# Cross-attention, layer norms and a top-2 routed expert feed-forward with shared expert

A Trainium2 kernel in raw Bass, and a series of changes to it. Each change is traced through the code, then its result is given.

Each engine runs its own instruction stream in one `nc.Block()`, and counting semaphores order the streams. A host-side `plan` interleaves "ring" tasks (context transposes, per-head query products, block maxima, shifts), scores, value products, sums and output projections, and the Pool, Scalar, Vector and tensor streams walk the same list. The tensor engine fills alternating PSUM banks, Vector evacuates many of them as high and low `F32R` halves, Scalar takes exponentials of maximum-shifted scores, and Pool adds the probabilities for the softmax denominator. Row `C` of `ctxT_hi` holds ones and row `C` of `g_hi` the negated row maximum, so the score matmul applies the shift itself. After the attention residual, a second layer norm feeds a router that keeps the top two experts, and the expert products are accumulated per half of the tokens and stored.

## The inputs

The reference program's inputs, by name, type and shape:

~~~text
x: float32 [4, 256, 128]
ctx_768: float32 [4, 1601, 96]
L0_xattn_Wq: float32 [128, 512]
L0_xattn_Wk: float32 [96, 512]
L0_xattn_Wv: float32 [96, 512]
L0_xattn_Wo: float32 [512, 128]
L0_xattn_bo: float32 [128]
L0_ffn_router_w: float32 [128, 8]
L0_ffn_router_b: float32 [8]
L0_ffn_sw1: float32 [128, 256]
L0_ffn_sb1: float32 [256]
L0_ffn_sw2: float32 [256, 128]
L0_ffn_sb2: float32 [128]
L0_ffn_rw1: float32 [8, 128, 256]
L0_ffn_rb1: float32 [8, 256]
L0_ffn_rw2: float32 [8, 256, 128]
L0_ffn_rb2: float32 [8, 128]
~~~

## The kernel

This version passes the check below.

~~~python
from contextlib import ExitStack
import concourse.bass as bass
from concourse import mybir
P = 128
ALU = mybir.AluOpType
ACT = mybir.ActivationFunctionType
F32 = mybir.dt.float32
F32R = mybir.dt.float32r
AX = mybir.AxisListType
LN_EPS = 1e-5
def key_units(chunks):
    return [list(range(c, min(c + 2, chunks))) for c in range(0, chunks, 2)]
def plan(batches, pairs, chunks, heads_per_pair, tiles, blocks):
    n_units = len(key_units(chunks))
    groups = (chunks + 3) // 4
    tasks = []
    for b in range(batches):
        tasks += [("turn", b, g) for g in range(groups)]
        for p in range(pairs):
            tasks.append(("g", b, p))
            tasks += [("max", b, p, i, t, k) for i in range(heads_per_pair) for t in range(tiles)
                      for k in range(blocks)]
            tasks.append(("shift", b, p))
    last_of = {t: n + 1 for n, t in enumerate(tasks)}
    per_batch = len(tasks) // batches
    start = last_of[("shift", 0, 0)]
    per_pair = pairs * n_units
    out, done, held = [], 0, None
    for b in range(batches):
        for p in range(pairs):
            for u in range(n_units):
                s = b * per_pair + p * n_units + u + 1
                want = round(start + (len(tasks) - start) * s / ((batches - 1) * per_pair))
                want = max(min(want, per_batch * (b + 2)), last_of[("shift", b, p)])
                while done < min(want, len(tasks)):
                    out.append(("ring", tasks[done]))
                    done += 1
                if p == 0:
                    out += [("ring", ("v", b, c)) for c in key_units(chunks)[u]]
                out.append(("scores", (b, p, u)))
                if held:
                    out.append(("values", held))
                held = (b, p, u)
                if u == 2 and (b, p) != (0, 0):
                    q = b * pairs + p - 1
                    out.append(("sums", (q // pairs, q % pairs)))
                    if q % pairs == pairs - 1:
                        out.append(("project", q // pairs))
    out += [("values", held), ("sums", (batches - 1, pairs - 1)), ("project", batches - 1)]
    return out
def build(nc, x, ctx_768, Wq, Wk, Wv, Wo, bo, router_w, router_b, sw1, sb1, sw2, sb2, rw1, rb1, rw2, rb2, out):
    B, S, D = x.shape
    L, C = ctx_768.shape[1:]
    INNER = Wq.shape[1]
    E, _, H = rw1.shape
    DH = 64
    HEADS = INNER // DH
    PAIRS = HEADS // 2
    T = S // P
    NT = B * T
    FULL = L // P
    REST = L - FULL * P
    CH = FULL + 1
    UNITS = key_units(CH)
    NU = len(UNITS)
    ROWC = C
    BLOCKS = 4
    BW = -(-L // BLOCKS)
    BW += BW % 2
    SCALE = float(DH) ** -0.5
    NE = E + 1
    HK = H // P
    HALF = 512
    NHALF = B * S // HALF
    TH = HALF // P
    WLO = 32
    assert D == P and 2 * DH == P and 0 < REST <= P and C + 1 <= P
    steps = plan(B, PAIRS, CH, 2, T, BLOCKS)
    ring_tasks = [w for kind, w in steps if kind == "ring"]
    ring_no, k = {}, 0
    for kind, w in steps:
        if kind == "ring":
            ring_no[w] = k
            k += 1
        if kind == "project":
            for what in ("y", "yt", "xt"):
                ring_no[(what, w)] = k
                k += 1
    def unit_no(b, p, u):
        return (b * PAIRS + p) * NU + u
    with ExitStack() as ctx:
        def sb(name, shape, dt=F32):
            return ctx.enter_context(nc.sbuf_tensor(name, shape, dt))
        def sem(name):
            return ctx.enter_context(nc.semaphore(name))
        ident = sb("ident", [P, P])
        x_sb = sb("x_sb", [P, NT, D])
        x1 = sb("x1", [P, NT, D])
        selectf = x1[:].rearrange("p a b -> p (a b)")[:, 0:E * P].rearrange("p (e q) -> p e q", e=E)
        xn = sb("xn", [P, NT, D])
        stats = sb("stats", [P, NT, 6])
        mv = sb("mv", [P, NT, 2])
        veps = sb("veps", [P, NT])
        rstd = sb("rstd", [P, NT])
        neg_half = sb("neg_half", [P, NT])
        xnT_hi = sb("xnT_hi", [P, B * S], F32R)
        xnT_lo = sb("xnT_lo", [P, B * S], F32R)
        ctx_raw = sb("ctx_raw", [P, 2, CH, C])
        ctxT_hi = sb("ctxT_hi", [C + 1, 2, L], F32R)
        ctxT_lo = sb("ctxT_lo", [C, 2, L], F32R)
        v_sb = sb("v_sb", [P, CH, INNER])
        g_hi = sb("g_hi", [C + 1, 2, HEADS, S], F32R)
        g_lo = sb("g_lo", [C, 2, HEADS, S], F32R)
        early = sb("early", [P, 2, INNER])
        wq_sb = early[:, 0, :]
        wk_sb = early[0:C, 1, :]
        wv_sb = sb("wv_sb", [C, INNER])
        wv_hi = sb("wv_hi", [C, INNER], F32R)
        wv_lo = sb("wv_lo", [C, INNER], F32R)
        wqT = sb("wqT", [P, PAIRS, D])
        wkT = sb("wkT", [P, PAIRS, C])
        m_all = sb("m", [D, 2, HEADS, C], F32R)
        m_hi, m_lo = m_all[:, 0], m_all[:, 1]
        wo_sb = sb("wo_sb", [P, PAIRS, D])
        maxes = sb("maxes", [P, 2, 2 * T, BLOCKS])
        neg_max = sb("neg_max", [P, 2, 2 * T, C + 1])
        probs = sb("probs", [P, 4, 2, 2 * S])
        work = sb("work", [P, 2, 2 * PAIRS * S])
        psum_keys = work[:, 0, :].rearrange("p (a b c) -> p a b c", a=2, b=2)
        ones = sb("ones", [P, DH])
        rden = sb("rden", [P, 2, S])
        oT = work[:, 1, :].rearrange("p (a b c) -> p a b c", a=2, b=PAIRS)
        yT = sb("yT", [P, S])
        bias_rows = sb("bias_rows", [NE * HK + 1, P])
        biasT = sb("biasT", [P, NE * HK + 1])
        w1_sb = work[:].rearrange("p a b -> p (a b)")[:, 0:NE * H].rearrange("p (e h) -> p e h", e=NE)
        w1_hi = sb("w1_hi", [D, NE, H], F32R)
        w1_lo = sb("w1_lo", [D, NE, H], F32R)
        w2_sb = sb("w2_sb", [P, NE, HK, D])
        rw_sb = sb("rw_sb", [D, E])
        rw_hi = sb("rw_hi", [D, E], F32R)
        rw_lo = sb("rw_lo", [D, E], F32R)
        rb_sb = sb("rb_sb", [P, E])
        b2_rows = sb("b2_rows", [P, D])
        select = sb("select", [P, E, P], F32R)
        before = sb("before", [P, E, E])
        logit = sb("logit", [P, NT, E])
        lmax = sb("lmax", [P, NT])
        lexp = sb("lexp", [P, NT, E])
        lsum = sb("lsum", [P, NT])
        rprob = sb("rprob", [P, NT, E])
        raw = ctx_raw[:].rearrange("p a b c -> p (a b c)")
        beats = raw[:, 0:NT * E * E].rearrange("p (t e j) -> p t e j", e=E, j=E)
        ties = raw[:, NT * E * E:2 * NT * E * E].rearrange("p (t e j) -> p t e j", e=E, j=E)
        rank = sb("rank", [P, NT, E])
        weight = sb("weight", [P, NT, E])
        wrow = early[:].rearrange("p a b -> p (a b)").rearrange("p (t r) -> p t r", t=NT)
        wT = m_all[:].rearrange("p a h c -> p (a h c)")[:, 0:B * S]
        w_hi = sb("w_hi", [P, NT, E], F32R)
        outT = xn[:].rearrange("p (h t) d -> p h (t d)", h=NHALF)
        out_sb = x_sb
        hid = probs[:, 0:2, :, :].rearrange("p a b c -> p (a b) c")
        hid_w = probs[:, 2:4, :, :].rearrange("p a b c -> p (a b) c")
        ps = ctx.enter_context(nc.psum_tensor("ps", [P, 8, 512], F32))
        def s_bank(n, c):
            return ps[:, 2 * (n % 2) + c, :]
        def ring(k):
            return ps[:, 4 + k % 2, :]
        def o_bank(pair):
            return ps[:, 6 + pair % 2, :]
        s_wqk, s_x, s_wv = sem("loaded_wqk"), sem("loaded_x"), sem("loaded_wv")
        s_ctx = [sem(f"loaded_ctx{b}") for b in range(B)]
        s_wo, s_bias, s_w1, s_w2 = sem("loaded_wo"), sem("loaded_bias"), sem("loaded_w1"), sem("loaded_w2")
        s_rw, s_b2 = sem("loaded_router"), sem("loaded_b2")
        pool_done = sem("pool_done")
        consts_ready = sem("consts_ready")
        w_split = sem("w_split")
        rstd_ready = sem("rstd_ready")
        var_ready = sem("var_ready")
        dve_done = sem("dve_done")
        setup_filled = sem("setup_filled")
        setup_taken = sem("setup_taken")
        xn_ready = sem("xn_ready")
        ring_filled = sem("ring_filled")
        ring_taken = sem("ring_taken")
        max_ready = sem("max_ready")
        scores_ready = sem("scores_ready")
        probs_ready = sem("probs_ready")
        values_done = sem("values_done")
        summed = sem("summed")
        sums_ready = sem("sums_ready")
        o_ready = sem("o_ready")
        o_taken = sem("o_taken")
        router_filled, router_taken = sem("router_filled"), sem("router_taken")
        logit_ready, lexp_ready, w_ready = sem("logit_ready"), sem("lexp_ready"), sem("w_ready")
        wt_filled, wt_taken = sem("wt_filled"), sem("wt_taken")
        bcast_ready, bcast_used = sem("bcast_ready"), sem("bcast_used")
        h_ready, hid_ready, hidw_ready = sem("h_ready"), sem("hid_ready"), sem("hidw_ready")
        w2_done = sem("w2_done")
        outT_taken = sem("outT_taken")
        back_filled, out_ready, s_out = sem("back_filled"), sem("out_ready"), sem("stored")
        block = ctx.enter_context(nc.Block())
        items = [(h, e, k) for h in range(NHALF) for e in [E] + list(range(E)) for k in range(HK)]
        NI = len(items)
        @block.sync
        def _(sp):
            sp.dma_start(wq_sb[:], Wq).then_inc(s_wqk, 16)
            sp.dma_start(wk_sb[:], Wk).then_inc(s_wqk, 16)
            for b in range(B):
                if b >= 2:
                    sp.wait_ge(ring_taken, ring_no[("turn", b - 2, (CH + 3) // 4 - 1)] + 1)
                sp.dma_start(ctx_raw[:, b % 2, 0:FULL, :],
                             ctx_768[b, 0:FULL * P].rearrange("(p j) d -> p j d", j=FULL)).then_inc(s_ctx[b], 16)
                sp.dma_start(ctx_raw[0:REST, b % 2, FULL, :], ctx_768[b, FULL * P:L]).then_inc(s_ctx[b], 16)
                if b == 0:
                    sp.dma_start(wv_sb[:], Wv).then_inc(s_wv, 16)
                if b == 1:
                    sp.dma_start(wo_sb[:], Wo.rearrange("(c p) d -> p c d", p=P)).then_inc(s_wo, 16)
                    sp.dma_start(w2_sb[:, 0:E], rw2.rearrange("e (k p) d -> p e k d", p=P)).then_inc(s_w2, 16)
                    sp.dma_start(w2_sb[:, E], sw2.rearrange("(k p) d -> p k d", p=P)).then_inc(s_w2, 16)
            for h in range(NHALF):
                sp.wait_ge(out_ready, h + 1)
                bb = HALF // S
                sp.dma_start(out[h * bb:(h + 1) * bb].rearrange("b (p j) d -> p b (j d)", j=T),
                             out_sb[:, h * TH:(h + 1) * TH, :].rearrange("p (b j) d -> p b (j d)", j=T)
                             ).then_inc(s_out, 16)
            sp.wait_ge(s_out, 16 * NHALF)
        @block.gpsimd
        def _(pool):
            g = nc.gpsimd
            n = 0
            for ap, value in ((ident, 0.0), (neg_max, 0.0), (ones, 1.0), (selectf, 0.0), (b2_rows, 0.0),
                              (before, 1.0), (neg_half, -0.5)):
                g.memset(ap if ap is selectf else ap[:], value).then_inc(pool_done, 1)
                n += 1
            pool.wait_ge(pool_done, n)
            g.affine_select(out=ident[:], in_=ident[:], compare_op=ALU.not_equal, fill=1.0, base=0,
                            pattern=[[-1, P]], channel_multiplier=1).then_inc(consts_ready, 1)
            for n_sel, base in enumerate((0, -WLO)):
                g.affine_select(out=selectf, in_=selectf, compare_op=ALU.not_equal, fill=1.0, base=base,
                                pattern=[[-1, E], [0, P]], channel_multiplier=1).then_inc(pool_done, 1)
                n += 1
                pool.wait_ge(pool_done, n)
            g.tensor_copy(select[:], selectf).then_inc(consts_ready, 1)
            g.affine_select(out=before[:], in_=before[:], compare_op=ALU.is_gt, fill=0.0, base=0,
                            pattern=[[1, E], [-1, E]], channel_multiplier=0).then_inc(consts_ready, 1)
            pool.wait_ge(var_ready, 1)
            g.tensor_tensor(rstd[:], veps[:], neg_half[:], ALU.pow).then_inc(rstd_ready, 1)
            pool.wait_ge(s_wv, 16)
            g.tensor_copy(wv_hi[:], wv_sb[:]).then_inc(pool_done, 1)
            pool.wait_ge(pool_done, n + 1)
            g.tensor_tensor(wv_lo[:], wv_sb[:], wv_hi[:].bitcast(F32), ALU.subtract).then_inc(w_split, 1)
            pool.wait_ge(s_w1, 32)
            pool.wait_ge(s_rw, 32)
            g.tensor_copy(w1_hi[:], w1_sb[:]).then_inc(pool_done, 1)
            g.tensor_copy(rw_hi[:], rw_sb[:]).then_inc(pool_done, 1)
            pool.wait_ge(pool_done, n + 3)
            g.tensor_tensor(w1_lo[:], w1_sb[:], w1_hi[:].bitcast(F32), ALU.subtract).then_inc(w_split, 1)
            g.tensor_tensor(rw_lo[:], rw_sb[:], rw_hi[:].bitcast(F32), ALU.subtract).then_inc(w_split, 1)
            done = [n + 3]
            def then_own(ins):
                done[0] += 1
                ins.then_inc(pool_done, 1)
                pool.wait_ge(pool_done, done[0])
            pool.wait_ge(w_split, 3)
            for kind, w in steps:
                if kind == "project":
                    pool.wait_ge(var_ready, w + 2)
                    t = slice(w * T, w * T + T)
                    g.tensor_tensor(rstd[:, t], veps[:, t], neg_half[:, t], ALU.pow).then_inc(rstd_ready, 1)
                if kind != "scores":
                    continue
                b, p, u = w
                n, pair = unit_no(*w), b * PAIRS + p
                acc = psum_keys[:, pair % 2]
                pool.wait_ge(probs_ready, n + 1)
                pr = probs[:, n % 4]
                if u == 0:
                    continue
                if u == 1:
                    if pair >= 2:
                        pool.wait_ge(o_ready, pair - 1)
                    g.tensor_tensor(acc, probs[:, (n - 1) % 4], pr, ALU.add).then_inc(summed, 1)
                elif u < NU - 1:
                    g.tensor_tensor(acc, acc, pr, ALU.add).then_inc(summed, 1)
                pool.wait_ge(summed, pair * (NU - 1) + min(u, NU - 2) + 0)
                if u == NU - 1:
                    then_own(g.tensor_tensor(acc[:, 0], acc[:, 0], acc[:, 1], ALU.add))
                    g.tensor_tensor(acc[0:REST, 0], acc[0:REST, 0], pr[0:REST, 0], ALU.add).then_inc(summed, 1)
        @block.scalar
        def _(act):
            act.dma_start(x_sb[:].rearrange("p (b j) d -> p b (j d)", j=T),
                          x.rearrange("b (p j) d -> p b (j d)", j=T)).then_inc(s_x, 16)
            act.dma_start(bias_rows[0:E * HK], rb1.rearrange("e (k p) -> (e k) p", p=P)).then_inc(s_bias, 16)
            act.dma_start(bias_rows[E * HK:NE * HK], sb1.rearrange("(k p) -> k p", p=P)).then_inc(s_bias, 16)
            act.dma_start(bias_rows[NE * HK:NE * HK + 1], bo.rearrange("(k p) -> k p", p=P)).then_inc(s_bias, 16)
            act.dma_start(w1_sb[:, 0:E], rw1.rearrange("e d h -> d e h")).then_inc(s_w1, 16)
            act.dma_start(w1_sb[:, E], sw1).then_inc(s_w1, 16)
            act.dma_start(rw_sb[:], router_w).then_inc(s_rw, 16)
            act.dma_start(rb_sb[:], router_b.rearrange("(o e) -> o e", o=1).to_broadcast([P, E])).then_inc(s_rw, 16)
            act.wait_ge(pool_done, 7)
            act.dma_start(b2_rows[0:E], rb2).then_inc(s_b2, 16)
            act.dma_start(b2_rows[WLO:WLO + E], rb2).then_inc(s_b2, 16)
            act.dma_start(b2_rows[E:E + 1], sb2.rearrange("(o d) -> o d", o=1)).then_inc(s_b2, 16)
            for kind, w in steps:
                if kind != "scores":
                    continue
                n, u = unit_no(*w), w[2]
                act.wait_ge(scores_ready, n + 1)
                if n >= 4:
                    act.wait_ge(values_done, n - 3)
                    pair, uu = (n - 4) // NU, (n - 4) % NU
                    act.wait_ge(summed, pair * (NU - 1) + max(uu, 1))
                wide = len(UNITS[u])
                rows = P if wide == 2 else REST
                s = ps[0:rows, 2 * (n % 2):2 * (n % 2) + wide, :]
                nc.scalar.activation(probs[0:rows, n % 4, 0:wide, :], s, ACT.Exp,
                                     scale=SCALE).then_inc(probs_ready, 1)
            act.wait_ge(logit_ready, 1)
            nc.scalar.activation(lexp[:], logit[:], ACT.Exp).then_inc(lexp_ready, 1)
            for n, (h, e, k) in enumerate(items):
                act.wait_ge(h_ready, n + 1)
                if n >= 4:
                    if items[n - 4][1] == E:
                        act.wait_ge(w2_done, n - 3)
                    else:
                        act.wait_ge(hidw_ready, n - 3)
                c = e * HK + k
                nc.scalar.activation(hid[:, n % 4, :], ps[:, n % 4, :], ACT.Gelu,
                                     bias=biasT[:, c:c + 1]).then_inc(hid_ready, 1)
        @block.vector
        def _(dve):
            v = nc.vector
            count = [0]
            def then_own(ins):
                count[0] += 1
                ins.then_inc(dve_done, 1)
                dve.wait_ge(dve_done, count[0])
            def halves(hi, lo, src, signal):
                then_own(v.tensor_copy(hi, src))
                v.tensor_tensor(lo, src, hi.bitcast(F32), ALU.subtract).then_inc(signal, 1)
            def moments(src, tiles):
                for t in tiles:
                    ins = v.bn_stats(stats[:, t, :], src[:, t, :])
                then_own(ins)
                for t in tiles:
                    ins = v.bn_aggr(mv[:, t, :], stats[:, t, :])
                then_own(ins)
                ts = slice(tiles[0], tiles[-1] + 1)
                v.tensor_scalar(veps[:, ts], mv[:, ts, 1], LN_EPS, None, ALU.add).then_inc(var_ready, 1)
            def normal(src, tiles, round_no):
                dve.wait_ge(rstd_ready, round_no)
                for t in tiles:
                    ins = v.tensor_scalar(xn[:, t, :], src[:, t, :], mv[:, t, 0:1], rstd[:, t:t + 1],
                                          ALU.subtract, ALU.mult)
                ins.then_inc(xn_ready, 1)
            then_own(v.memset(ctxT_hi[C:C + 1, :, :].bitcast(F32), 1.0))
            dve.wait_ge(setup_filled, 1)
            v.tensor_copy(wqT[:], ps[:, 0, :].rearrange("p (c d) -> p c d", c=PAIRS)).then_inc(setup_taken, 1)
            dve.wait_ge(setup_filled, 2)
            v.tensor_copy(wkT[:], ps[:, 1, 0:PAIRS * C].rearrange("p (c d) -> p c d", c=PAIRS)
                          ).then_inc(setup_taken, 1)
            dve.wait_ge(s_x, 16)
            dve.wait_ge(pool_done, 7)
            moments(x_sb, range(NT))
            for i in range(2):
                dve.wait_ge(setup_filled, 3 + i)
                hs = slice(i, HEADS, 2)
                halves(m_hi[:, hs, :], m_lo[:, hs, :],
                       ps[:, 2 + i, 0:PAIRS * C].rearrange("p (h c) -> p h c", h=PAIRS), setup_taken)
            normal(x_sb, range(NT), 1)
            for i in range(2):
                dve.wait_ge(setup_filled, 5 + i)
                cs = slice(i * 512, (i + 1) * 512)
                halves(xnT_hi[:, cs], xnT_lo[:, cs], ps[:, 4 + i, :], setup_taken)
            dve.wait_ge(setup_filled, 7)
            v.tensor_copy(biasT[:], ps[:, 6, 0:NE * HK + 1]).then_inc(setup_taken, 1)
            for kind, w in steps:
                if kind == "ring":
                    k = ring_no[w]
                    src = ring(k)
                    dve.wait_ge(ring_filled, k + 1)
                    b = w[1]
                    if w[0] == "turn":
                        c0 = 4 * w[2] * P
                        c1 = min(c0 + 4 * P, L)
                        if w[2] == 0 and b >= 2:
                            dve.wait_ge(scores_ready, unit_no(b - 2, PAIRS - 1, NU - 1) + 1)
                        halves(ctxT_hi[0:C, b % 2, c0:c1], ctxT_lo[:, b % 2, c0:c1], src[0:C, 0:c1 - c0], ring_taken)
                    elif w[0] == "g":
                        hs = slice(2 * w[2], 2 * w[2] + 2)
                        gv = src[0:C, :].rearrange("p (h s) -> p h s", h=2)
                        halves(g_hi[0:C, b % 2, hs, :], g_lo[:, b % 2, hs, :], gv, ring_taken)
                    elif w[0] == "v":
                        c = w[2]
                        rows = P if c < FULL else REST
                        if b >= 1:
                            dve.wait_ge(values_done, unit_no(b - 1, PAIRS - 1, c // 2) + 1)
                        v.tensor_copy(v_sb[0:rows, c, :], src[0:rows, :]).then_inc(ring_taken, 1)
                    elif w[0] == "max":
                        _, b, p, i, t, blk = w
                        v.tensor_reduce(maxes[:, p % 2, i * T + t, blk:blk + 1], src[:, 0:BW], AX.X,
                                        ALU.max).then_inc(ring_taken, 1)
                        if (i, t, blk) == (1, T - 1, BLOCKS - 1):
                            dve.wait_ge(ring_taken, k + 1)
                            v.tensor_reduce(neg_max[:, p % 2, :, C], maxes[:, p % 2, :, :], AX.X, ALU.max,
                                            negate=True).then_inc(max_ready, 1)
                    elif w[0] == "shift":
                        p = w[2]
                        v.tensor_copy(g_hi[C:C + 1, b % 2, 2 * p:2 * p + 2, :],
                                      src[C:C + 1, :].rearrange("p (h s) -> p h s", h=2)).then_inc(ring_taken, 1)
                elif kind == "sums":
                    b, p = w
                    pair = b * PAIRS + p
                    dve.wait_ge(o_ready, pair + 1)
                    then_own(v.reciprocal(rden[:, pair % 2, :], o_bank(pair)[:, S:2 * S]))
                    v.tensor_tensor(oT[:, b % 2, p, :], o_bank(pair)[:, 0:S], rden[:, pair % 2, :],
                                    ALU.mult).then_inc(o_taken, 1)
                elif kind == "project":
                    b = w
                    tiles = range(b * T, (b + 1) * T)
                    k = ring_no[("y", b)]
                    dve.wait_ge(ring_filled, k + 1)
                    v.tensor_scalar(yT[:], ring(k)[:, 0:S], biasT[:, NE * HK:NE * HK + 1], None,
                                    ALU.add).then_inc(ring_taken, 1)
                    k = ring_no[("yt", b)]
                    dve.wait_ge(ring_filled, k + 1)
                    v.tensor_tensor(x1[:, b * T:(b + 1) * T, :],
                                    ring(k)[:, 0:T * D].rearrange("p (t d) -> p t d", t=T),
                                    x_sb[:, b * T:(b + 1) * T, :], ALU.add).then_inc(ring_taken, 1)
                    dve.wait_ge(ring_taken, k + 1)
                    moments(x1, tiles)
                    normal(x1, tiles, b + 2)
                    k = ring_no[("xt", b)]
                    dve.wait_ge(ring_filled, k + 1)
                    halves(xnT_hi[:, b * S:(b + 1) * S], xnT_lo[:, b * S:(b + 1) * S], ring(k)[:, 0:S], ring_taken)
            then_own(v.memset(wrow, 0.0))
            dve.wait_ge(router_filled, 1)
            dve.wait_ge(s_rw, 32)
            then_own(v.tensor_tensor(logit[:], ps[:, 4, 0:NT * E].rearrange("p (t e) -> p t e", e=E),
                                     rb_sb[:].unsqueeze(1).to_broadcast([P, NT, E]), ALU.add))
            then_own(v.tensor_reduce(lmax[:], logit[:], AX.X, ALU.max))
            v.tensor_tensor(logit[:], logit[:], lmax[:].unsqueeze(2).to_broadcast([P, NT, E]),
                            ALU.subtract).then_inc(logit_ready, 1)
            dve.wait_ge(lexp_ready, 1)
            then_own(v.tensor_reduce(lsum[:], lexp[:], AX.X, ALU.add))
            then_own(v.reciprocal(lsum[:], lsum[:]))
            then_own(v.tensor_tensor(rprob[:], lexp[:], lsum[:].unsqueeze(2).to_broadcast([P, NT, E]), ALU.mult))
            dve.wait_ge(consts_ready, 3)
            for t in range(NT):
                of_j = rprob[:, t, :].unsqueeze(1).to_broadcast([P, E, E])
                of_e = rprob[:, t, :].unsqueeze(2).to_broadcast([P, E, E])
                v.tensor_tensor(beats[:, t], of_j, of_e, ALU.is_gt)
                ins = v.tensor_tensor(ties[:, t], of_j, of_e, ALU.is_equal)
            then_own(ins)
            then_own(v.tensor_tensor(ties[:], ties[:], before[:].unsqueeze(1).to_broadcast([P, NT, E, E]), ALU.mult))
            then_own(v.tensor_tensor(beats[:], beats[:], ties[:], ALU.add))
            then_own(v.tensor_reduce(rank[:], beats[:], AX.X, ALU.add))
            then_own(v.scalar_tensor_tensor(weight[:], rank[:], 2.0, rprob[:], ALU.is_lt, ALU.mult))
            then_own(v.tensor_copy(w_hi[:], weight[:]))
            hi = w_hi[:].bitcast(F32)
            v.tensor_copy(wrow[:, :, 0:E], hi)
            v.tensor_tensor(wrow[:, :, WLO:WLO + E], weight[:], hi, ALU.subtract)
            v.memset(wrow[:, :, E:E + 1], 1.0).then_inc(w_ready, 1)
            for i in range(NHALF):
                dve.wait_ge(wt_filled, i + 1)
                v.tensor_copy(wT[:, i * HALF:(i + 1) * HALF], ps[:, 4 + i % 2, :]).then_inc(wt_taken, 1)
            nb = 0
            for n, (h, e, k) in enumerate(items):
                if e < E:
                    dve.wait_ge(hid_ready, n + 1)
                    if n >= 4:
                        dve.wait_ge(w2_done, n - 3)
                    if k == 0:
                        nb += 1
                        dve.wait_ge(bcast_ready, nb)
                    ins = v.tensor_tensor(hid_w[:, n % 4, :], ps[:, 4 + (nb - 1) % 2, :], hid[:, n % 4, :], ALU.mult)
                    ins.then_inc(hidw_ready, 1)
                else:
                    dve.wait_ge(hid_ready, n + 1)
                    v.memset(hid_w[0:1, n % 4, 0:1], 0.0).then_inc(hidw_ready, 1)
                if n % (NI // NHALF) == NI // NHALF - 1:
                    h_no = h
                    dve.wait_ge(w2_done, n + 1)
                    v.tensor_copy(outT[:, h_no, :], ps[:, 6 + h_no % 2, :]).then_inc(outT_taken, 1)
                    dve.wait_ge(back_filled, h_no + 1)
                    v.tensor_tensor(out_sb[:, h_no * TH:(h_no + 1) * TH, :],
                                    ps[:, 6 + h_no % 2, :].rearrange("p (t d) -> p t d", t=TH),
                                    x1[:, h_no * TH:(h_no + 1) * TH, :], ALU.add).then_inc(out_ready, 1)
        @block.tensor
        def _(pe):
            mm, turn = nc.tensor.matmul, nc.tensor.transpose
            idr = ident[:]
            def three(dst, a_hi, a_lo, b_hi, b_lo, start=True, stop=True):
                mm(dst, a_hi, b_hi, start=start, stop=False)
                mm(dst, a_hi, b_lo, start=False, stop=False)
                return mm(dst, a_lo, b_hi, start=False, stop=stop)
            pe.wait_ge(consts_ready, 1)
            pe.wait_ge(s_wqk, 32)
            for c in range(PAIRS):
                ins = turn(ps[:, 0, c * D:(c + 1) * D], wq_sb[:, c * P:(c + 1) * P], idr)
            ins.then_inc(setup_filled, 1)
            for c in range(PAIRS):
                ins = turn(ps[:, 1, c * C:(c + 1) * C], wk_sb[:, c * P:(c + 1) * P], idr[0:C, 0:C])
            ins.then_inc(setup_filled, 1)
            pe.wait_ge(setup_taken, 2)
            for h in range(HEADS):
                r = DH * (h % 2)
                ins = mm(ps[:, 2 + h % 2, (h // 2) * C:(h // 2 + 1) * C], wqT[r:r + DH, h // 2, :],
                         wkT[r:r + DH, h // 2, :], start=True, stop=True)
                if h >= HEADS - 2:
                    ins.then_inc(setup_filled, 1)
            pe.wait_ge(xn_ready, 1)
            for t in range(NT):
                ins = turn(ps[:, 4 + t // 4, (t % 4) * P:(t % 4 + 1) * P], xn[:, t, :], idr)
                if t % 4 == 3:
                    ins.then_inc(setup_filled, 1)
            pe.wait_ge(s_bias, 48)
            nb = NE * HK + 1
            turn(ps[:, 6, 0:nb], bias_rows[:, :], idr[0:nb, 0:nb]).then_inc(setup_filled, 1)
            pe.wait_ge(setup_taken, 7)
            def ring_free(k):
                if k >= 2:
                    pe.wait_ge(ring_taken, k - 1)
            for kind, w in steps:
                if kind == "ring":
                    k = ring_no[w]
                    dst = ring(k)
                    b = w[1]
                    ring_free(k)
                    if w[0] == "turn":
                        if w[2] == 0:
                            pe.wait_ge(s_ctx[b], 32)
                        for c in range(4 * w[2], min(4 * w[2] + 4, CH)):
                            rows = P if c < FULL else REST
                            j = c - 4 * w[2]
                            ins = turn(dst[0:C, j * P:j * P + rows], ctx_raw[0:rows, b % 2, c, :],
                                       idr[0:rows, 0:rows])
                    elif w[0] == "g":
                        for i in range(2):
                            h = 2 * w[2] + i
                            q = slice(b * S, (b + 1) * S)
                            ins = three(dst[0:C, i * S:(i + 1) * S], m_hi[:, h, :], m_lo[:, h, :],
                                        xnT_hi[:, q], xnT_lo[:, q])
                    elif w[0] == "v":
                        c = w[2]
                        rows = P if c < FULL else REST
                        pe.wait_ge(w_split, 1)
                        pe.wait_ge(ring_taken, ring_no[("turn", b, c // 4)] + 1)
                        ks = slice(c * P, c * P + rows)
                        ins = three(dst[0:rows, :], ctxT_hi[0:C, b % 2, ks], ctxT_lo[:, b % 2, ks], wv_hi[:], wv_lo[:])
                    elif w[0] == "max":
                        _, b, p, i, t, blk = w
                        pe.wait_ge(ring_taken, ring_no[("g", b, p)] + 1)
                        k0 = min(blk * BW, L - BW)
                        ins = mm(dst[:, 0:BW], g_hi[0:C, b % 2, 2 * p + i, t * P:(t + 1) * P],
                                 ctxT_hi[0:C, b % 2, k0:k0 + BW], start=True, stop=True)
                    elif w[0] == "shift":
                        p = w[2]
                        pe.wait_ge(max_ready, b * PAIRS + p + 1)
                        for j in range(2 * T):
                            ins = turn(dst[0:C + 1, j * P:(j + 1) * P], neg_max[:, p % 2, j, :], idr)
                    ins.then_inc(ring_filled, 1)
                elif kind == "scores":
                    b, p, u = w
                    n = unit_no(*w)
                    pe.wait_ge(ring_taken, ring_no[("shift", b, p)] + 1)
                    if n >= 2:
                        pe.wait_ge(probs_ready, n - 1)
                    for j, c in enumerate(UNITS[u]):
                        rows = P if c < FULL else REST
                        ks = slice(c * P, c * P + rows)
                        dst = s_bank(n, j)[0:rows, :]
                        gh = g_hi[:, b % 2, 2 * p:2 * p + 2, :].rearrange("p h s -> p (h s)")
                        gl = g_lo[:, b % 2, 2 * p:2 * p + 2, :].rearrange("p h s -> p (h s)")
                        mm(dst, ctxT_hi[:, b % 2, ks], gh, start=True, stop=False)
                        mm(dst, ctxT_hi[0:C, b % 2, ks], gl, start=False, stop=False)
                        ins = mm(dst, ctxT_lo[:, b % 2, ks], gh[0:C], start=False, stop=True)
                    ins.then_inc(scores_ready, 1)
                elif kind == "values":
                    b, p, u = w
                    n, pair = unit_no(*w), b * PAIRS + p
                    pe.wait_ge(probs_ready, n + 1)
                    if u == 0 and pair >= 2:
                        pe.wait_ge(o_taken, pair - 1)
                    for j, c in enumerate(UNITS[u]):
                        rows = P if c < FULL else REST
                        if p == 0:
                            pe.wait_ge(ring_taken, ring_no[("v", b, c)] + 1)
                        for i in range(2):
                            h = 2 * p + i
                            ins = mm(o_bank(pair)[DH * i:DH * (i + 1), 0:S], v_sb[0:rows, c, h * DH:(h + 1) * DH],
                                     probs[0:rows, n % 4, j, i * S:(i + 1) * S], start=(c == 0), stop=(c == CH - 1))
                    ins.then_inc(values_done, 1)
                elif kind == "sums":
                    b, p = w
                    pair = b * PAIRS + p
                    pe.wait_ge(summed, (pair + 1) * (NU - 1))
                    for i in range(2):
                        ins = mm(o_bank(pair)[DH * i:DH * (i + 1), S:2 * S], ones[:, :],
                                 psum_keys[:, pair % 2, 0, i * S:(i + 1) * S], start=True, stop=True)
                    ins.then_inc(o_ready, 1)
                elif kind == "project":
                    b = w
                    k = ring_no[("y", b)]
                    ring_free(k)
                    pe.wait_ge(o_taken, (b + 1) * PAIRS)
                    pe.wait_ge(s_wo, 16)
                    for c in range(PAIRS):
                        ins = mm(ring(k)[:, 0:S], wo_sb[:, c, :], oT[:, b % 2, c, :], start=(c == 0),
                                 stop=(c == PAIRS - 1))
                    ins.then_inc(ring_filled, 1)
                    k = ring_no[("yt", b)]
                    ring_free(k)
                    pe.wait_ge(ring_taken, ring_no[("y", b)] + 1)
                    for t in range(T):
                        ins = turn(ring(k)[:, t * D:(t + 1) * D], yT[:, t * P:(t + 1) * P], idr)
                    ins.then_inc(ring_filled, 1)
                    k = ring_no[("xt", b)]
                    ring_free(k)
                    pe.wait_ge(xn_ready, b + 2)
                    for t in range(T):
                        ins = turn(ring(k)[:, t * P:(t + 1) * P], xn[:, b * T + t, :], idr)
                    ins.then_inc(ring_filled, 1)
            last_ring = max(ring_no.values()) + 1
            pe.wait_ge(ring_taken, last_ring)
            pe.wait_ge(w_split, 3)
            for t in range(NT):
                q = slice(t * P, (t + 1) * P)
                ins = three(ps[:, 4, t * E:(t + 1) * E], xnT_hi[:, q], xnT_lo[:, q], rw_hi[:], rw_lo[:])
            ins.then_inc(router_filled, 1)
            def first(n):
                h, e, k = items[n]
                if n >= 4:
                    pe.wait_ge(hid_ready, n - 3)
                q = slice(h * HALF, (h + 1) * HALF)
                ks = slice(k * P, (k + 1) * P)
                three(ps[:, n % 4, :], w1_hi[:, e, ks], w1_lo[:, e, ks], xnT_hi[:, q], xnT_lo[:, q]
                      ).then_inc(h_ready, 1)
            def weight_rows():
                pe.wait_ge(w_ready, 1)
                for i in range(NHALF):
                    for t in range(TH):
                        ins = turn(ps[:, 4 + i % 2, t * P:(t + 1) * P], wrow[:, i * TH + t, :], idr)
                    ins.then_inc(wt_filled, 1)
                pe.wait_ge(s_b2, 48)
            sent = [0]
            def spread(h, e):
                nb = sent[0]
                if nb < 2:
                    pe.wait_ge(wt_taken, NHALF)
                if nb >= 2:
                    pe.wait_ge(hidw_ready, last_use[nb - 2] + 1)
                mm(ps[:, 4 + nb % 2, :], select[:, e, :], wT[:, h * HALF:(h + 1) * HALF], start=True,
                   stop=True).then_inc(bcast_ready, 1)
                sent[0] += 1
            last_use = [n for n, (h, e, k) in enumerate(items) if e < E and k == HK - 1]
            def second(n):
                h, e, k = items[n]
                per = NI // NHALF
                if n % per == 0:
                    pe.wait_ge(wt_taken, NHALF)
                    mm(ps[:, 6 + h % 2, :], b2_rows[:], wT[:, h * HALF:(h + 1) * HALF].bitcast(F32), start=True,
                       stop=False)
                pe.wait_ge(hidw_ready, n + 1)
                src = hid if e == E else hid_w
                ins = mm(ps[:, 6 + h % 2, :], w2_sb[:, e, k, :], src[:, n % 4, :], start=False,
                         stop=(n % per == per - 1))
                ins.then_inc(w2_done, 1)
                if n % per == per - 1:
                    pe.wait_ge(outT_taken, h + 1)
                    for t in range(TH):
                        ins = turn(ps[:, 6 + h % 2, t * P:(t + 1) * P], outT[:, h, t * P:(t + 1) * P], idr)
                    ins.then_inc(back_filled, 1)
            LAG = 2
            pe.wait_ge(s_w2, 32)
            for n in range(NI + LAG):
                if n < NI:
                    first(n)
                    if n == 1:
                        weight_rows()
                    h, e, k = items[n]
                    if e < E and k == 0:
                        spread(h, e)
                if n >= LAG:
                    second(n - LAG)
_INS = ["x", "ctx_768", "L0_xattn_Wq", "L0_xattn_Wk", "L0_xattn_Wv", "L0_xattn_Wo", "L0_xattn_bo",
        "L0_ffn_router_w", "L0_ffn_router_b", "L0_ffn_sw1", "L0_ffn_sb1", "L0_ffn_sw2", "L0_ffn_sb2",
        "L0_ffn_rw1", "L0_ffn_rb1", "L0_ffn_rw2", "L0_ffn_rb2"]
def kernel(**inputs):
    import numpy as _np
    import concourse.bacc as _bacc
    from concourse import mybir as _mybir
    from concourse.bass_utils import run_bass_kernel_spmd as _run
    nc = _bacc.Bacc("TRN2", target_bir_lowering=False, num_devices=1)
    arrays, args = {}, []
    for name in _INS:
        a = _np.ascontiguousarray(inputs[name])
        arrays[f"in_{name}_dram"] = a
        args.append(nc.dram_tensor(f"in_{name}_dram", a.shape, _mybir.dt.from_np(a.dtype), kind="ExternalInput").ap())
    shape = inputs["x"].shape
    out = nc.dram_tensor("out_0_dram", shape, _mybir.dt.from_np(_np.dtype("float32")), kind="ExternalOutput").ap()
    build(nc, *args, out)
    r = _run(nc, [arrays], core_ids=[0])
    return r.results[0]["out_0_dram"]
~~~

## The check

Each version is built for the chip and then run in the instruction-level simulator with its race detector on. The run must end, and the outputs must be finite and agree with the reference within bounds. A version can fail by a data race (a PSUM bank conflict among them), a semaphore race, a deadlock, NaN or inf, wrong values, a read of memory that it has not written, or a refusal by the build. The simulator fills memory that was never written with NaN and refuses most reads of bytes that still belong to an earlier tile.

## Change 1, to the kernel above

~~~diff
--- before.py
+++ after.py
@@ -495,7 +495,7 @@
                 mm(dst, a_hi, b_hi, start=start, stop=False)
                 mm(dst, a_hi, b_lo, start=False, stop=False)
                 return mm(dst, a_lo, b_hi, start=False, stop=stop)
-            pe.wait_ge(consts_ready, 1)
+            pe.wait_ge(consts_ready, 2)
             pe.wait_ge(s_wqk, 32)
             for c in range(PAIRS):
                 ins = turn(ps[:, 0, c * D:(c + 1) * D], wq_sb[:, c * P:(c + 1) * P], idr)
~~~

The change raises the first wait of the tensor engine on `consts_ready` from 1 to 2. Two things are to be checked: whether Pool brings `consts_ready` to 2 without needing anything that the tensor engine does after this wait, and whether a count of 2 implies that `ident` is complete before the first `turn` reads it.

Three Pool instructions increment `consts_ready`: the `ident` select, `g.tensor_copy(select[:], selectf)` and the `before` select. Ahead of the second, Pool passes three waits, all on `pool_done`. The first needs 7, from the seven memsets; the next two need 8 and 9, from the two `selectf` selects, each issued just before its wait. Pool's first wait on another engine, `pool.wait_ge(var_ready, 1)`, stands behind all three increments. So the count reaches 2 while the tensor engine is still held, and no circle forms.

The `ident` select is issued first of the three. By the Trainium skill (GPSIMD Engine Reference), an instruction completes when all eight Q7 cores are done, and each core takes its instructions in strict FIFO order. The `select` copy therefore cannot complete before the `ident` select has, and a count of 2 means both are complete. The first `turn` with `idr` comes after this wait and reads a finished identity. `dve.wait_ge(consts_ready, 3)` still counts the same three increments, `before` included.

Verdict: it passes the check.

Result: the version passed the check.

## Change 2, to the kernel above

~~~diff
--- before.py
+++ after.py
@@ -365,7 +365,7 @@
             moments(x_sb, range(NT))
             for i in range(2):
                 dve.wait_ge(setup_filled, 3 + i)
-                hs = slice(i, HEADS, 2)
+                hs = slice(i * PAIRS, (i + 1) * PAIRS)
                 halves(m_hi[:, hs, :], m_lo[:, hs, :],
                        ps[:, 2 + i, 0:PAIRS * C].rearrange("p (h c) -> p h c", h=PAIRS), setup_taken)
             normal(x_sb, range(NT), 1)
~~~

The change makes each of the two Vector copies into `m_hi` and `m_lo` fill a contiguous run of `PAIRS` heads instead of every second head. Two things are to be checked: whether bank `2 + i` of `ps` holds exactly the heads that `hs` names, in that order, and whether the `setup_filled` count awaited for each bank follows the last matmul into it.

For head `h` the matmul writes bank `2 + h % 2` at column block `h // 2`. The copy into `wqT` splits the 512 columns of `ps[:, 0, :]` into `PAIRS` blocks of 128, so there are 4 pairs and 8 heads. Bank 2 holds heads 0, 2, 4, 6 and bank 3 holds heads 1, 3, 5, 7. The new `hs` names slots 0 to 3 for bank 2 and 4 to 7 for bank 3. Slots 1, 2, 3 take heads 2, 4, 6 and slots 4, 5, 6 take heads 1, 3, 5; only slots 0 and 7 match.

The two groups of `turn` bring `setup_filled` to 2. `if h >= HEADS - 2` adds one after head 6, the last into bank 2, and one after head 7, the last into bank 3. Matmuls complete in program order, so the waits for 3 and 4 hold.

All slots are written and ordered, but the "g" step reads `m_hi[:, h, :]` as head `h`. Six heads weight their own columns of `v_sb` with another head's probabilities, and the output is finite but wrong.

Verdict: it gives wrong values.

Result: the version gave wrong values.

~~~text
output 0 (4, 256, 128): relative error 3.279e-01 (under 2e-2 is asked for); farthest at (0, 134, 117): -2.6232542991638184 for 1.6217600107192993
~~~

## Change 3, to the kernel above

~~~diff
--- before.py
+++ after.py
@@ -354,7 +354,6 @@
                     ins = v.tensor_scalar(xn[:, t, :], src[:, t, :], mv[:, t, 0:1], rstd[:, t:t + 1],
                                           ALU.subtract, ALU.mult)
                 ins.then_inc(xn_ready, 1)
-            then_own(v.memset(ctxT_hi[C:C + 1, :, :].bitcast(F32), 1.0))
             dve.wait_ge(setup_filled, 1)
             v.tensor_copy(wqT[:], ps[:, 0, :].rearrange("p (c d) -> p c d", c=PAIRS)).then_inc(setup_taken, 1)
             dve.wait_ge(setup_filled, 2)
@@ -365,7 +364,7 @@
             moments(x_sb, range(NT))
             for i in range(2):
                 dve.wait_ge(setup_filled, 3 + i)
-                hs = slice(i, HEADS, 2)
+                hs = slice(i * PAIRS, (i + 1) * PAIRS)
                 halves(m_hi[:, hs, :], m_lo[:, hs, :],
                        ps[:, 2 + i, 0:PAIRS * C].rearrange("p (h c) -> p h c", h=PAIRS), setup_taken)
             normal(x_sb, range(NT), 1)
~~~

The change removes the Vector memset of row `C` of `ctxT_hi` and makes each copy into `m_hi` and `m_lo` fill a contiguous run of heads. Two things are to be checked: whether row `C` of `ctxT_hi` holds 1.0 before the score matmuls read it, and whether bank `2 + i` of `ps` holds the heads that `hs` now names.

The writes of `ctxT_hi` that remain are those of the "turn" steps, `halves(ctxT_hi[0:C, b % 2, c0:c1], ...)`, which cover rows 0 to `C` - 1. The "v" and "max" steps read `ctxT_hi[0:C, ...]`, which is within them. The first matmul of a "scores" step, `mm(dst, ctxT_hi[:, b % 2, ks], gh, start=True, stop=False)`, takes all `C + 1` rows, because row `C` multiplies the negated maximum that "shift" puts in `g_hi`. The first "scores" step, for batch 0, pair 0, unit 0, thus reads a row that was never written. On a chip the shift would be scaled by leftover bytes.

For the heads, the matmuls still send head `h` to bank `2 + h % 2` at block `h // 2`. With 8 heads, bank 2 holds 0, 2, 4, 6, while `hs` now files them in slots 0 to 3; bank 3's heads 1, 3, 5, 7 go to slots 4 to 7. Six slots hold another head. That second fault yields finite numbers that show only when outputs are compared, whereas the first score matmul already stops on the unwritten row.

Verdict: it reads memory that it has not written, or goes out of bounds.

Result: the version read memory that it had not written, or went out of bounds.

~~~text
RuntimeError: Attempt to read data for sbuf tensor ctxT_hi (id: 18) accessed memory that's partially uninitialized
~~~
